# A change to a kernel

A Trainium2 kernel in raw Bass. Each change is traced through the code before it is run; then its result is given, and at the end why.

## The inputs

From the reference program:

~~~python
kernel_name = 'mk_gnn_ffn_d2_gnn_r8_8d4dd6'
~~~

The reference program's inputs, by name, type and shape:

~~~text
x: float32 [6250, 256]
src: int32 [206250]
dst: int32 [206250]
edge_attr_3: float32 [206250, 3]
L0_gnn_W: float32 [256, 256]
L0_gnn_a_src: float32 [8, 32]
L0_gnn_a_dst: float32 [8, 32]
L0_gnn_edge_W: float32 [256, 3]
L0_gnn_edge_b: float32 [256]
L0_gnn_bias: float32 [256]
L0_ffn_Wr: float32 [256, 8]
L0_ffn_br: float32 [8]
L0_ffn_ln_g: float32 [8, 256]
L0_ffn_ln_b: float32 [8, 256]
L0_ffn_W1: float32 [8, 256, 1024]
L0_ffn_b1: float32 [8, 1024]
L0_ffn_W2: float32 [8, 1024, 256]
L0_ffn_b2: float32 [8, 256]
L1_gnn_W: float32 [256, 256]
L1_gnn_attn_l: float32 [1, 8, 32]
L1_gnn_attn_r: float32 [1, 8, 32]
L1_gnn_bias: float32 [256]
L1_ffn_gate_w: float32 [256, 8]
L1_ffn_gate_b: float32 [8]
L1_ffn_w1: float32 [8, 256, 1024]
L1_ffn_b1: float32 [8, 1024]
L1_ffn_w2: float32 [8, 1024, 256]
L1_ffn_b2: float32 [8, 256]
~~~

## The kernel

This version passes the check below. Parts that the changes do not touch are left out, as marked.

~~~python
from contextlib import ExitStack
import numpy as np
import concourse.bass as bass
from concourse import mybir
F32 = mybir.dt.float32
BF16 = mybir.dt.bfloat16
I32 = mybir.dt.int32
ALU = mybir.AluOpType
ACT = mybir.ActivationFunctionType
AX_X = mybir.AxisListType.X
P = 128
N, D, E = 6250, 256, 206250
HEADS, DH = 8, 32
NT = -(-N // P)
# ... lines 15 to 24 left out
NR = P * EC // RB
CH = 4
CK = P
BE = CH * CK
UN = 6
# ... lines 30 to 40 left out
EPS = 1e-5
ROW = D + HEADS
PAIRS = 9
K_ENC = PAIRS * 4
def semaphores(nc, ctx, prefix):
    taken = []
    def retire():
        nc.clear_and_free_semaphores(taken)
        nc.all_engine_barrier()
    def sem(name):
        taken.append(nc.alloc_semaphore(prefix + name))
        return taken[-1]
    ctx.callback(retire)
    return sem
def hold(eng, sem, value, passed):
    eng.wait_ge(sem, value)
    eng.sem_inc(passed, 1)
def plan_phase(nc, io, dr):
    with ExitStack() as ctx:
        sb = lambda n, s, d: ctx.enter_context(nc.sbuf_tensor("pl_" + n, s, d))
        ps = lambda n, s: ctx.enter_context(nc.psum_tensor("pl_" + n, s, F32))
        sem = semaphores(nc, ctx, "pl_")
# ... lines 63 to 74 left out
        ident = sb("ident", [P, P], F32)
# ... lines 76 to 109 left out
        s_in, s_attr, s_pad, s_const, s_pe, s_tab = (sem(n) for n in ("in", "attr", "pad", "const", "pe", "tab"))
        s_out, s_row, s_wq, s_bt, s_rix, s_zp = (sem(n) for n in ("out", "row", "wq", "bt", "rix", "zp"))
        s_pass, s_split, s_rest, s_bl, s_grid = (sem(n) for n in ("pass", "split", "rest", "bl", "grid"))
        s_win, s_go, s_cp, s_step, s_chain, s_tile = (sem(n) for n in ("win", "go", "cp", "step", "chain", "tile"))
# ... lines 114 to 117 left out
        block = ctx.enter_context(nc.Block())
# ... lines 119 to 199 left out
        def _(act):
            act.wait_ge(s_attr, 32)
            nc.scalar.copy(part[:, 0, :, :], attr[:, :, :].rearrange("p e c -> p c e")).then_inc(s_split, 1)
            for i in range(1, 3):
                act.wait_ge(s_rest, i)
                nc.scalar.copy(part[:, i, :, :], rest[:, :, :]).then_inc(s_split, 1)
            act.wait_ge(s_pad, 7)
            act.wait_ge(s_split, 3)
            for i in range(3):
                for c in range(3):
                    act.dma_start(dr["attrp"][4 * i + c, 0:P * EC].rearrange("(p e) -> p e", p=P), part[:, i, c, :]).then_inc(s_tab, 16)
                act.dma_start(dr["attrp"][4 * i + 3, 0:P * EC].rearrange("(p e) -> p e", p=P),
                              ones[:, 0 if i == 0 else 1, :]).then_inc(s_tab, 16)
            act.dma_start(dr["attrp"][:, P * EC:EP], tail_b[:, :]).then_inc(s_tab, 16)
# ... lines 214 to 251 left out
            def done(ins):
                steps[0] += 1
                ins.then_inc(s_chain, 1)
                v.wait_ge(s_chain, steps[0])
# ... lines 256 to 379 left out
def node_phase(nc, io, dr, layer):
    first = layer == 0
    with ExitStack() as ctx:
        sb = lambda n, s, d: ctx.enter_context(nc.sbuf_tensor(f"n{layer}_" + n, s, d))
        ps = lambda n, s: ctx.enter_context(nc.psum_tensor(f"n{layer}_" + n, s, F32))
        sem = semaphores(nc, ctx, f"n{layer}_")
        U = 7
        xs = sb("xs", [P, NT, D], F32)
        st = sb("st", [P, NT, 6], F32)
        mean = sb("mean", [P, NT], F32)
        var = sb("var", [P, NT], F32)
        dif = sb("dif", [P, NT], F32)
        std = sb("std", [P, NT], F32)
        rstd = sb("rstd", [P, NT], F32)
        w_in = sb("w_in", [P, 2, D], F32)
        w = sb("w", [P, 2, D], F32)
        avec = sb("avec", [P, 2, 2], F32)
        amask = sb("amask", [P, 2, HEADS], F32)
        amat = sb("amat", [P, 2, 2 * HEADS], F32)
        ident = sb("ident", [P, P], F32)
        ncol = sb("ncol", [P, NT], F32)
        eps = sb("eps", [P, 1], F32)
        xg = sb("xg", [P, U, D], F32)
        xt = sb("xt", [P, U, 2, P], F32)
        ht = sb("ht", [P, U, P, 2], F32)
        row = sb("row", [P, U, ROW], F32)
        wcol = sb("wcol", [P, U, HEADS, 2], F32)
        ps_x = ps("ps_x", [P, 2, 512])
        ps_h = ps("ps_h", [P, 2, 512])
        ps_t = ps("ps_t", [P, 2, 512])
        ps_a = ps("ps_a", [P, 2, 512])
        s_x = [sem(f"x{c}") for c in range(U)]
        s_w, s_const, s_zero, s_stat, s_var, s_std, s_xn, s_chain = (sem(n) for n in ("w", "const", "zero", "stat", "var", "std", "xn", "chain"))
        s_wt, s_wts, s_amat, s_xt, s_xts, s_h, s_hts, s_hrow, s_a, s_acp, s_pass, s_passp, s_xg, s_pa = (
            sem(n) for n in ("wt", "wts", "amat", "xt", "xts", "h", "hts", "hrow", "a", "acp", "pass", "passp", "xg", "pa"))
        s_st = [sem(f"st{k}") for k in range(U)]
# ... lines 416 to 419 left out
        block = ctx.enter_context(nc.Block())
# ... lines 421 to 452 left out
        def _(pool):
            nc.gpsimd.memset(ident[:, :], 0.0).then_inc(s_const, 1)
            nc.gpsimd.memset(amask[:, :, :], 1.0).then_inc(s_const, 1)
            pool.wait_ge(s_const, 2)
            nc.gpsimd.affine_select(out=ident[:, :], in_=ident[:, :], compare_op=ALU.not_equal, fill=1.0, base=0,
                                    pattern=[[-1, P]], channel_multiplier=1).then_inc(s_const, 1)
            nc.gpsimd.affine_select(out=amask[:, :, :], in_=amask[:, :, :], compare_op=ALU.is_ge, fill=0.0, base=0,
                                    pattern=[[P, 2], [-DH, HEADS]], channel_multiplier=1).then_inc(s_const, 1)
            pool.wait_ge(s_const, 4)
            nc.gpsimd.affine_select(out=amask[:, :, :], in_=amask[:, :, :], compare_op=ALU.is_ge, fill=0.0, base=DH - 1,
                                    pattern=[[-P, 2], [DH, HEADS]], channel_multiplier=-1).then_inc(s_const, 1)
            nc.gpsimd.iota(ncol[:, :], pattern=[[P, NT]], base=0, channel_multiplier=1,
                           allow_small_or_imprecise_dtypes=True).then_inc(s_const, 1)
        @block.tensor
        def _(pe):
            pe.wait_ge(s_const, 6)
            pe.wait_ge(s_w, 48)
            if first:
                for o in range(2):
                    for i in range(2):
                        mm = nc.tensor.transpose(ps_x[:, i, o * P:(o + 1) * P], w_in[:, o, i * P:(i + 1) * P], ident[:, :])
# ... lines 474 to 476 left out
            def turn(i, k):
                hold(pe, s_xg, i * U + (k + 1), s_passp)
                hold(pe, s_xts, left(i, k), s_passp)
                for c in range(2):
                    mm = nc.tensor.transpose(ps_x[:, slot(k), c * P:(c + 1) * P], xg[:, k, c * P:(c + 1) * P], ident[:, :])
                mm.then_inc(s_xt, 1)
            def project(i, k):
                hold(pe, s_xts, i * U + (k + 3), s_passp)
                hold(pe, s_hrow, left(i, k), s_passp)
                hold(pe, s_hts, left(i, k), s_passp)
                for c in range(2):
                    nc.tensor.matmul(ps_h[:, slot(k), 0:D], xt[:, k, c, :], w[:, c, :], start=(c == 0), stop=(c == 1))
                for o in range(2):
                    for c in range(2):
                        mm = nc.tensor.matmul(ps_t[:, slot(k), o * P:(o + 1) * P], w[:, c, o * P:(o + 1) * P], xt[:, k, c, :],
                                              start=(c == 0), stop=(c == 1))
                mm.then_inc(s_h, 1)
            def logits(i, k):
                hold(pe, s_hts, i * U + (k + 3), s_passp)
                hold(pe, s_acp, left(i, k), s_passp)
                for o in range(2):
                    mm = nc.tensor.matmul(ps_a[:, slot(k), 0:2 * HEADS], ht[:, k, :, o], amat[:, o, :], start=(o == 0), stop=(o == 1))
                mm.then_inc(s_a, 1)
# ... lines 500 to 510 left out
        def _(act):
            if first:
                act.wait_ge(s_wt, 1)
                nc.scalar.copy(w[:, :, :], ps_x[:, 0:2, 0:D]).then_inc(s_wts, 1)
            else:
                act.wait_ge(s_w, 48)
                nc.scalar.copy(w[:, :, :], w_in[:, :, :]).then_inc(s_wts, 1)
            act.wait_ge(s_var, 1)
            nc.scalar.activation(std[:, :], var[:, :], ACT.Sqrt, bias=eps[:, 0:1]).then_inc(s_std, 1)
            act.wait_ge(s_wts, 1)
            act.sem_inc(s_xts, 2)
            act.sem_inc(s_hrow, 2)
            def copy_x(i, k):
                hold(act, s_xt, i * U + (k + 1), s_pa)
                nc.scalar.copy(xt[:, k, :, :], ps_x[:, slot(k), 0:D].rearrange("p (c n) -> p c n", c=2)).then_inc(s_xts, 1)
            def copy_h(i, k):
                hold(act, s_h, i * U + (k + 1), s_pa)
                hold(act, s_st[k], i * n_st + 16, s_pa)
                nc.scalar.copy(row[:, k, 0:D], ps_h[:, slot(k), 0:D]).then_inc(s_hrow, 1)
            with act.Fori(0, NT // U) as i:
                copy_x(i, 0)
                copy_x(i, 1)
                for k in range(U):
                    if k + 2 < U:
                        copy_x(i, k + 2)
                    copy_h(i, k)
        @block.vector
        def _(v):
            steps = [0]
            def done(ins):
                steps[0] += 1
                ins.then_inc(s_chain, 1)
                v.wait_ge(s_chain, steps[0])
            done(nc.vector.memset(eps[:, :], EPS))
            if first:
                nc.vector.memset(xs[:, NT - 1, :], 0.0).then_inc(s_zero, 1)
            v.wait_ge(s_const, 6)
            v.wait_ge(s_w, 48)
# ... lines 549 to 551 left out
            v.sem_inc(s_amat, 1)
            for c in range(U):
                v.wait_ge(s_x[c], 32 if first and c == U - 1 else 16)
                for t in range(c * U, (c + 1) * U):
                    nc.vector.bn_stats(st[:, t, :], xs[:, t, :]).then_inc(s_stat, 1)
            v.wait_ge(s_stat, NT)
# ... lines 558 to 563 left out
            v.sem_inc(s_var, 1)
            v.wait_ge(s_std, 1)
            done(nc.vector.reciprocal(rstd[:, :], std[:, :]))
            v.sem_inc(s_hts, 2)
            v.sem_inc(s_acp, 2)
            def normalise(i, k):
                t = i * U + k
                nc.vector.tensor_scalar(xg[:, k, :], xs[:, bass.ds(t, 1), :], mean[:, bass.ds(t, 1)], rstd[:, bass.ds(t, 1)],
                                        ALU.subtract, ALU.mult).then_inc(s_xg, 1)
            def copy_ht(i, k):
                hold(v, s_h, i * U + (k + 1), s_pass)
                hold(v, s_st[k], i * n_st + 16, s_pass)
                nc.vector.tensor_copy(ht[:, k, :, :], ps_t[:, slot(k), 0:D].rearrange("p (c n) -> p n c", c=2)).then_inc(s_hts, 1)
            def copy_a(i, k):
                hold(v, s_a, i * U + (k + 1), s_pass)
                nc.vector.tensor_copy(wcol[:, k, :, 0], ncol[:, bass.ds(i * U + k, 1)].to_broadcast([P, HEADS]))
                nc.vector.tensor_copy(wcol[:, k, :, 1], ps_a[:, slot(k), HEADS:2 * HEADS])
                nc.vector.tensor_copy(row[:, k, D:ROW], ps_a[:, slot(k), 0:HEADS]).then_inc(s_acp, 1)
            with v.Fori(0, NT // U) as i:
                for k in range(U):
                    normalise(i, k)
                for k in range(U):
                    copy_ht(i, k)
# ... lines 587 to 592 stand in the diff
        sb = lambda n, s, d: ctx.enter_context(nc.sbuf_tensor(f"e{layer}_" + n, s, d))
        ps = lambda n, s: ctx.enter_context(nc.psum_tensor(f"e{layer}_" + n, s, F32))
        sem = semaphores(nc, ctx, f"e{layer}_")
        ident = sb("ident", [P, P], F32)
        hmask = sb("hmask", [P, 2, HEADS], F32)
        own_i = sb("own_i", [P, HEADS], I32)
        prow_i = sb("prow_i", [P, 1], I32)
        own = sb("own", [P, HEADS], F32)
        prow = sb("prow", [P, 1], F32)
        dstb = sb("dstb", [P, UN, BE], I32)
        idx = sb("idx", [P, UN, CH], I32)
        wc = sb("wc", [P, UN, 2], F32)
        nf = sb("nf", [P, UN], F32)
        htw = sb("htw", [P, UN, WIN, 2], F32)
        at = sb("at", [K_ENC, UN, BE], BF16)
        rows = sb("rows", [P, UN, CH, ROW], F32)
# ... lines 609 to 638 left out
        s_nb, s_const, s_w, s_wp, s_we, s_init = (sem(n) for n in ("nb", "const", "w", "wp", "we", "init"))
        s_load = [sem(f"load{k}") for k in range(UN)]
        s_rows = [sem(f"rows{k}") for k in range(UN)]
        s_enc, s_relu, s_bd, s_s, s_a, s_lk, s_exp, s_t, s_pt, s_o, s_fin, s_out = (
            sem(n) for n in ("enc", "relu", "bd", "s", "a", "lk", "exp", "t", "pt", "o", "fin", "out"))
        s_rep, s_tab0 = sem("rep"), sem("tabf")
        s_nf, s_tab = ([sem(f"{n}{k}") for k in range(2)] for n in ("nf", "tab"))
        s_v, s_pv, s_pp, s_pa, s_ps, s_pg = (sem(n) for n in ("v", "pv", "pp", "pa", "ps", "pg"))
# ... lines 647 to 651 left out
        block = ctx.enter_context(nc.Block())
        @block.sync
        def _(sp):
            sp.dma_start(nbi[0:1, :], dr["nblk"][:, :]).then_inc(s_nb, 16)
            if first:
                with nc.allow_non_contiguous_dma(reason="a 256 x 3 matrix transposed, once"):
                    sp.dma_start(w_st[0:3, :], io["L0_gnn_edge_W"].rearrange("o c -> c o")).then_inc(s_w, 16)
                sp.dma_start(w_st[3:4, :], io["L0_gnn_edge_b"].rearrange("(a o) -> a o", a=1)).then_inc(s_w, 16)
# ... lines 660 to 676 left out
            def load(k, n, e):
# ... lines 678 to 680 left out
                sp.dma_start(wc[:, k, :], dr["wcol"][bass.ds(n, WIN), :].rearrange("t (h c) -> (t h) c", c=2)).then_inc(s_load[k], 16)
                if first:
                    sp.dma_start(at[:, k, :], dr["attrp"][:, bass.ds(e, BE)].unsqueeze(0).to_broadcast([3, PARTS, BE])).then_inc(s_load[k], 16)
                    sp.dma_start(htw[:, k, :, :].rearrange("p t c -> p (t c)"), dr["hT"][:, bass.ds(n * 2, 2 * WIN)]).then_inc(s_load[k], 16)
            def store(b, k, n):
                hold(sp, s_out, b * 16 + 16 * UN, s_ps)
                hold(sp, s_fin, b + 3, s_ps)
                sp.dma_start(dr["agg"][bass.ds(n, WIN), :].rearrange("t (h c) -> (t h) c", c=DH), res[:, k, :]).then_inc(s_out, 16)
# ... lines 689 to 702 left out
            steps = steps_of(sp)
# ... lines 704 to 757 left out
        def _(pe):
# ... lines 759 to 781 left out
            def turn(b, p):
                hold(pe, s_exp, b + 1, s_pp)
                hold(pe, s_pt, b + 1, s_pp)
                for j in range(CH):
                    mm = nc.tensor.transpose(ps_t[:, p, j * P:(j + 1) * P], prob[:, p, j * CK:(j + 1) * CK], ident[:, :])
                mm.then_inc(s_t, 1)
            def total(b, k, p):
                hold(pe, s_pt, b + 2, s_pp)
                hold(pe, s_fin, b + 1, s_pp)
                for j in range(CH):
                    mm = nc.tensor.matmul(ps_o[:, p, 0:D], pt[0:CK, p, j * P:(j + 1) * P], rows[0:CK, k, j, 0:D],
# ... lines 793 to 806 left out
            steps = steps_of(pe)
# ... lines 808 to 823 left out
        def _(act):
            act.sem_inc(s_relu, 1)
            act.sem_inc(s_pt, 1)
# ... lines 827 to 831 left out
            def repeat(b, k, turns, p):
# ... lines 833 to 835 left out
                nc.scalar.copy(arep[0:CK, p, :, :, :], rows[0:CK, k, :, D:ROW].unsqueeze(2).to_broadcast([CK, CH, WIN, HEADS])).then_inc(s_rep, 1)
            def copy_t(b, p):
# ... lines 838 to 840 left out
                nc.scalar.copy(pt[:, p, :], ps_t[:, p, :]).then_inc(s_pt, 1)
# ... lines 842 to 860 left out
            steps = steps_of(act)
# ... lines 862 to 872 left out
        def _(v):
# ... lines 874 to 877 left out
            nc.vector.tensor_single_scalar(prow_i[:, :], prow_i[:, :], HEADS - 1, ALU.bitwise_and).then_inc(s_init, 1)
# ... lines 879 to 884 left out
            if first:
                v.wait_ge(s_w, 32)
                nc.vector.tensor_copy(w_part[:, 0, :], w_st[:, :]).then_inc(s_init, 1)
                v.wait_ge(s_init, 8)
                nc.vector.tensor_tensor(w_rest[:, :], w_st[:, :], w_part[:, 0, :], ALU.subtract).then_inc(s_init, 1)
# ... lines 890 to 892 left out
                nc.vector.tensor_tensor(w_rest[:, :], w_rest[:, :], w_part[:, 1, :], ALU.subtract).then_inc(s_init, 1)
                v.wait_ge(s_init, 11)
                nc.vector.tensor_copy(w_part[:, 2, :], w_rest[:, :]).then_inc(s_wp, 1)
            v.sem_inc(s_a, 1)
            v.sem_inc(s_fin, 2)
            def diagonal(k, turns, p):
                hold(v, s_load[k], turns * n_load + n_load, s_pv)
                for half in range(2):
                    ins = nc.vector.tensor_tensor(bd[:, p, half, :].rearrange("p (t h) -> p t h", h=HEADS),
                                                  htw[:, k, :, half].unsqueeze(2).to_broadcast([P, WIN, HEADS]),
                                                  hmask[:, half, :].unsqueeze(1).to_broadcast([P, WIN, HEADS]), ALU.mult)
                ins.then_inc(s_bd, 1)
            FIN, SCO = 6, 6
            def counted(base):
                n = [0]
                def did(ins):
                    ins.then_inc(s_v, 1)
                    n[0] += 1
                    return base + n[0]
                return n, did
            def need(count):
                hold(v, s_v, count, s_pv)
            def masks(k, turns, p):
                hold(v, s_load[k], turns * n_load + n_load, s_pv)
                return nc.vector.tensor_scalar(mask[:, p, :], dstb[:, k, :], wc[:, k, 0:1], MASKED, ALU.not_equal, ALU.mult)
            def sums_a(b, p, k, did):
                hold(v, s_o, b + 2, s_pv)
                did(nc.vector.tensor_tensor(dia[:, :, :], ps_o[:, p, 0:D].rearrange("p (h c) -> p h c", h=HEADS),
                                            own[:, :].unsqueeze(2).to_broadcast([P, HEADS, DH]), ALU.mult))
                return did(nc.vector.scalar_tensor_tensor(den[:, 0:1], den[:, 0:1], corr[:, k:k + 1], denb[:, k:k + 1], ALU.mult, ALU.add))
            def sums_b(c_den, did):
                need(c_den)
                did(nc.vector.tensor_reduce(dg[:, :], dia[:, :, :].rearrange("p h c -> p c h"), AX_X, ALU.add))
                return did(nc.vector.tensor_scalar(den[:, 1:2], den[:, 0:1], 1e-10, None, ALU.max))
            def sums_c(c_pos, k, did):
                need(c_pos)
                did(nc.vector.reciprocal(den[:, 2:3], den[:, 1:2]))
                return did(nc.vector.scalar_tensor_tensor(acc[:, :], acc[:, :], corr[:, k:k + 1], dg[:, :], ALU.mult, ALU.add))
            def sums_d(b, c_acc, k):
                need(c_acc)
                hold(v, s_out, b * 16 + 16, s_pv)
                nc.vector.tensor_scalar(res[:, k, :], acc[:, :], den[:, 2:3], None, ALU.mult).then_inc(s_fin, 1)
            def finish(b, p, k, base):
                _, did = counted(base)
                sums_d(b, sums_c(sums_b(sums_a(b, p, k, did), did), k, did), k)
            def step(b, k, turns, p, base, sums):
                n, did = counted(base)
                kn, kp, kf = (k + 1) % UN, (k - 1) % UN, (k - 2) % UN
                inside, behind = sums and not first, sums and first
                if inside:
                    c_den = sums_a(b - 2, p, kf, did)
                did(masks(kn, turns if k + 1 < UN else turns + 1, 1 - p))
                if inside:
                    c_pos = sums_b(c_den, did)
                else:
                    need(base)
                hold(v, s_s, b + 1, s_pv)
                nc.vector.tensor_tensor_reduce(
                    out=x[:, :], in0=ps_s[:, p, :], in1=mask[:, p, :], scale=1.0, scalar=3.0 * MASKED,
                    op0=ALU.add, op1=ALU.max, accum_out=mx[:, 0:1]).then_inc(s_a, 1)
                if inside:
                    c_acc = sums_c(c_pos, kf, did)
                if behind:
                    diagonal(kn, turns if k + 1 < UN else turns + 1, 1 - p)
                hold(v, s_a, b + 2, s_pv)
                if k % HALF_UN == 0:
                    hold(v, s_nf[k // HALF_UN], turns * 16 + 16, s_pv)
                c_mx = did(nc.vector.tensor_scalar(mx[:, 1:2], mx[:, 0:1], wc[:, k, 1:2], -1.0, ALU.add, ALU.mult))
                c_z = did(nc.vector.tensor_scalar(z[:, :], x[:, :], wc[:, k, 1:2], 0.2, ALU.add, ALU.mult))
                need(c_mx)
                did(nc.vector.tensor_tensor(nmo[:, k:k + 1], negm[:, kp:kp + 1], nf[:, k:k + 1], ALU.subtract))
                c_lm = did(nc.vector.scalar_tensor_tensor(mx[:, 2:3], mx[:, 1:2], 0.2, mx[:, 1:2], ALU.mult, ALU.min))
                if inside:
                    sums_d(b - 2, c_acc, kf)
                need(c_z)
                did(nc.vector.scalar_tensor_tensor(lk[:, p, :], x[:, :], wc[:, k, 1:2], z[:, :], ALU.add, ALU.max))
                need(c_lm)
                nc.vector.scalar_tensor_tensor(negm[:, k:k + 1], mx[:, 2:3], -FLOOR, nmo[:, k:k + 1], ALU.min, ALU.min).then_inc(s_lk, 1)
                assert n[0] == SCO + (FIN if inside else 0), n
                if behind:
                    finish(b - 2, p, kf, base + SCO)
            if first:
                diagonal(0, 0, 0)
                diagonal(1, 0, 1)
            masks(0, 0, 0).then_inc(s_v, 1)
            step(0, 0, 0, 0, 1, False)
            if first:
                diagonal(2, 0, 0)
            step(1, 1, 0, 1, 1 + SCO, False)
            steps = steps_of(v)
            before = 1 + 2 * SCO
            with v.Fori(0, steps) as i:
                for q in range(UN):
                    step(i * UN + (q + 2), (q + 2) % UN, i + (q + 2) // UN, q % 2,
                         i * (UN * (FIN + SCO)) + (q * (FIN + SCO) + before), True)
            for q in range(2):
                finish(steps * UN + q, q, q, steps * (UN * (FIN + SCO)) + (before + q * FIN))
TB = 256
SUB = TB // P
EXP, FF = 8, 1024
FC = FF // P
DC = D // P
CAP = -(-(5 * N) // (4 * EXP))
R = 7
XW = D + 2
FMAX = 3.4028234e38
def max_blocks(top):
    return (top * N + EXP * (TB - 1)) // TB
def ffn_phases(nc, io, dr, layer, src, rows_in, out):
    first = layer == 0
    top = 2 if first else 1
    nblk_max = max_blocks(top)
    n_slot = (nblk_max + 4) * TB
    n_tab = nblk_max + 8
    xb = dr["xb"]
# ... lines 1008 to 1010 left out
    with ExitStack() as outer:
# ... lines 1012 to 1014 left out
        with ExitStack() as ctx:
            sb = lambda n, s, d: ctx.enter_context(nc.sbuf_tensor(f"r{layer}_" + n, s, d))
            ps = lambda n, s: ctx.enter_context(nc.psum_tensor(f"r{layer}_" + n, s, F32))
            sem = semaphores(nc, ctx, f"r{layer}_")
            ag = sb("ag", [P, 2, R, D], F32)
            bias = sb("bias", [P, D], F32)
            xs = sb("xs", [P, NT, D], F32)
            xt = sb("xt", [P, NT, XW], F32)
            slot_i = sb("slot_i", [P, 2, NT], I32)
            wgt = sb("wgt", [P, 2, NT], F32)
            st = sb("st", [P, NT, 6], F32)
            lnv = sb("lnv", [P, 5, NT], F32)
            eps = sb("eps", [P, 1], F32)
            ident = sb("ident", [P, P], F32)
# ... lines 1029 to 1032 left out
            xg = sb("xg", [P, R, D], F32)
# ... lines 1034 to 1050 left out
            ps_x = ps("ps_x", [P, 3, 512])
            ps_l = ps("ps_l", [P, 512 // EXP, EXP])
            ps_c = ps("ps_c", [P, 2, 512])
            s_x = [sem(f"x{c}") for c in range(R)]
            s_ag = [sem(f"ag{c}") for c in range(2)]
            s_w, s_const, s_zero, s_fill, s_sum, s_chain, s_stat, s_var, s_std, s_agu, s_xtn = (
                sem(n) for n in ("w", "const", "zero", "fill", "sum", "chain", "stat", "var", "std", "agu", "xtn"))
            s_xg, s_t, s_xT, s_l, s_lg, s_pick, s_cnt, s_slot, s_sc, s_pp, s_pa, s_pv, s_soft, s_exp, s_in = (
                sem(n) for n in ("xg", "t", "xT", "l", "lg", "pick", "cnt", "slot", "sc", "pp", "pa", "pv", "soft", "exp", "in"))
            s_kept, s_w1 = sem("kept"), sem("w1")
            s_top = [sem(f"top{c}") for c in range(R)]
            pslot = lambda k: k % 2 if k < R - 1 else 2
            block = ctx.enter_context(nc.Block())
            @block.sync
            def _(sp):
                def keep_rows(c):
                    sp.dma_start(rows_in[c * R * P:(c + 1) * R * P, :].rearrange("(t p) d -> p t d", p=P),
                                 xs[:, c * R:(c + 1) * R, :]).then_inc(s_kept, 16)
                sp.wait_ge(s_zero, 2)
                for c in range(R):
                    rest = N - (NT - 1) * P
                    if first and c == R - 1:
                        sp.dma_start(xs[:, c * R:NT - 1, :], src[c * R * P:(NT - 1) * P, :].rearrange("(t p) d -> p t d", p=P)).then_inc(s_x[c], 16)
                        sp.dma_start(xs[0:rest, NT - 1, :], src[(NT - 1) * P:N, :]).then_inc(s_x[c], 16)
                    else:
                        sp.dma_start(xs[:, c * R:(c + 1) * R, :],
                                     src[c * R * P:(c + 1) * R * P, :].rearrange("(t p) d -> p t d", p=P)).then_inc(s_x[c], 16)
# ... lines 1078 to 1081 left out
                    if c == 0:
                        sp.dma_start(bias[:, :], io["L0_gnn_bias" if first else "L1_gnn_bias"].partition_broadcast(P)).then_inc(s_w, 16)
                        sp.dma_start(wr[:, :, :], io[names["wr"]].rearrange("(c p) e -> p c e", p=P)).then_inc(s_w, 16)
                        sp.dma_start(br[:, :], io[names["br"]].partition_broadcast(P)).then_inc(s_w, 16)
# ... lines 1086 to 1093 left out
                sp.sem_inc(s_in, 1)
                sp.wait_ge(s_kept, 16 * (R + 1))
            @block.gpsimd
            def _(pool):
# ... lines 1098 to 1101 left out
                nc.gpsimd.affine_select(out=ident[:, :], in_=ident[:, :], compare_op=ALU.not_equal, fill=1.0, base=0,
                                        pattern=[[-1, P]], channel_multiplier=1).then_inc(s_const, 1)
                nc.gpsimd.affine_select(out=upper[:, :], in_=upper[:, :], compare_op=ALU.is_ge, fill=0.0, base=-1,
                                        pattern=[[1, P]], channel_multiplier=-1).then_inc(s_const, 1)
                nc.gpsimd.iota(iota8[:, :], pattern=[[1, EXP]], base=0, channel_multiplier=0,
                               allow_small_or_imprecise_dtypes=True).then_inc(s_const, 1)
                nc.gpsimd.iota(iotan[:, :], pattern=[[P, NT]], base=0, channel_multiplier=1,
                               allow_small_or_imprecise_dtypes=True).then_inc(s_const, 1)
                nc.gpsimd.iota(blkrow[:, :], pattern=[[1, n_tab]], base=0, channel_multiplier=0,
                               allow_small_or_imprecise_dtypes=True).then_inc(s_const, 1)
# ... lines 1112 to 1127 left out
            def _(pe):
                pe.wait_ge(s_const, 8)
                pe.wait_ge(s_w, 48)
                def turn(i, k):
                    hold(pe, s_xg, i * R + (k + 1), s_pp)
                    hold(pe, s_xT, i * R + (k + 1), s_pp)
                    for c in range(DC):
                        mm = nc.tensor.transpose(ps_x[:, pslot(k), c * P:(c + 1) * P], xg[:, k, c * P:(c + 1) * P], ident[:, :])
                    mm.then_inc(s_t, 1)
                def logits(i, k):
                    hold(pe, s_xT, i * R + (k + 3), s_pp)
                    for c in range(DC):
                        mm = nc.tensor.matmul(ps_l[:, bass.ds(i * R + k, 1), :], xT[:, k, c, :], wr[:, c, :], start=(c == 0), stop=(c == DC - 1))
                    mm.then_inc(s_l, 1)
                with pe.Fori(0, NT // R) as i:
                    turn(i, 0)
                    turn(i, 1)
                    for k in range(R):
                        if k + 2 < R:
                            turn(i, k + 2)
                        logits(i, k)
                pe.wait_ge(s_pick, 1)
                picks = pick[:, :, :].rearrange("p t e -> p (t e)")
                nc.tensor.matmul(ps_c[:, 0, 0:NT * EXP], upper[:, :], picks, start=True, stop=True)
                nc.tensor.matmul(ps_c[:, 1, 0:NT * EXP], allone[:, :], picks, start=True, stop=True).then_inc(s_cnt, 1)
            @block.scalar
            def _(act):
                act.wait_ge(s_var, 1)
                nc.scalar.activation(lnv[:, 3, :], lnv[:, 1, :], ACT.Sqrt, bias=eps[:, 0:1]).then_inc(s_std, 1)
                if first:
                    act.wait_ge(s_var, 2)
                    nc.scalar.activation(lnv[:, 3, :], lnv[:, 1, :], ACT.Sqrt, bias=eps[:, 0:1]).then_inc(s_std, 1)
                act.sem_inc(s_xT, 2)
                with act.Fori(0, NT // R) as i:
                    for k in range(R):
                        hold(act, s_t, i * R + (k + R + 1), s_pa)
                        nc.scalar.copy(xT[:, k, :, :], ps_x[:, pslot(k), 0:D].rearrange("p (c n) -> p c n", c=DC)).then_inc(s_xT, 1)
                act.wait_ge(s_soft, 1)
                nc.scalar.activation(pr[:, :, :], tmp[:, :, :], ACT.Exp).then_inc(s_exp, 1)
# ... lines 1167 to 1169 left out
                def done(ins):
                    steps[0] += 1
                    ins.then_inc(s_chain, 1)
                    v.wait_ge(s_chain, steps[0])
# ... lines 1174 to 1306 left out
        with ExitStack() as ctx:
# ... lines 1308 to 1310 left out
            ident = sb("ident", [P, P], F32)
# ... lines 1312 to 1322 left out
            wt = sb("wt", [P, 2, SUB], F32)
# ... lines 1324 to 1328 left out
            ps_x = ps("ps_x", [P, DC, TB])
            ps_h = ps("ps_h", [P, 4, 512])
            ps_y = ps("ps_y", [P, SUB, 512])
            s_const, s_t, s_xT, s_h, s_act, s_y, s_yc, s_pp, s_pa, s_pv, s_ps = (
                sem(n) for n in ("const", "t", "xT", "h", "act", "y", "yc", "pp", "pa", "pv", "ps"))
# ... lines 1334 to 1343 left out
            def _(sp):
                def load(b, k):
                    e = sp.value_load(tab_i[0:1, bass.ds(b, 1)], min_val=0, max_val=EXP - 1)
                    one = lambda name: io[name][bass.ds(e, 1)]
                    sp.dma_start(xin[:, k, :, :], xb[bass.ds(b * TB, TB), :].rearrange("(s p) d -> p s d", p=P)).then_inc(s_ldx[k], 16)
                    if first:
                        sp.dma_start(lng[:, k, :], one("L0_ffn_ln_g").rearrange("a (p c) -> (a p) c", c=DC)).then_inc(s_ldx[k], 16)
                        sp.dma_start(lnb[:, k, :], one("L0_ffn_ln_b").rearrange("a (p c) -> (a p) c", c=DC)).then_inc(s_ldx[k], 16)
                    sp.dma_start(w1[:, k, :, :], one(names["w1"]).rearrange("a (p c) f -> (a p) c f", c=DC)).then_inc(s_ldw[k], 16)
                    sp.dma_start(w2[:, k, :, :], one(names["w2"]).rearrange("a (p j) d -> (a p) j d", j=FC)).then_inc(s_ldw[k], 16)
                    sp.dma_start(b1[:, k, :], one(names["b1"]).rearrange("a (p j) -> (a p) j", j=FC)).then_inc(s_ldw[k], 16)
                    sp.dma_start(b2[:, k, :], one(names["b2"]).rearrange("a d -> (a d)").partition_broadcast(P)).then_inc(s_ldw[k], 16)
                for k in range(2):
                    load(k, k)
                pairs = sp.value_load(cnt_i[0:1, 0:1], min_val=1, max_val=(nblk_max + 1) // 2)
                with sp.Fori(0, pairs) as i:
                    for k in range(2):
                        hold(sp, s_yc, i * 2 + (k + 2), s_ps)
                        load(i * 2 + (k + 2), k)
                for k in range(2):
                    hold(sp, s_ldx[k], pairs * n_ldx + n_ldx, s_ps)
                    hold(sp, s_ldw[k], pairs * n_ldw + n_ldw, s_ps)
# ... lines 1366 to 1393 left out
            def _(pe):
                pe.wait_ge(s_const, 2)
                def turn(k):
                    for c in range(DC):
                        for s in range(SUB):
                            mm = nc.tensor.transpose(ps_x[:, c, s * P:(s + 1) * P],
                                                     xin[:, k, s, 0:D].rearrange("p (m c) -> p c m", c=DC)[:, c, :], ident[:, :])
                    mm.then_inc(s_t, 1)
# ... lines 1402 to 1404 left out
                with pe.Fori(0, pairs) as i:
                    for k in range(2):
                        hold(pe, s_ldw[k], i * n_ldw + n_ldw, s_pp)
                        hold(pe, s_xT, i * 2 + (k + 1), s_pp)
                        for j in range(FC):
                            hold(pe, s_act, i * (2 * FC) + (k * FC + j + 1), s_pp)
                            for c in range(DC):
                                mm = nc.tensor.matmul(ps_h[:, j % 4, 0:TB],
                                                      w1[:, k, c, :].rearrange("p (m j) -> p j m", j=FC)[:, j, :],
                                                      xT[:, k, c, :], start=(c == 0), stop=(c == DC - 1))
                            mm.then_inc(s_h, 1)
# ... lines 1416 to 1418 left out
                        for j in range(FC):
                            hold(pe, s_act, i * (2 * FC) + (k * FC + j + 5), s_pp)
                            for s in range(SUB):
                                mm = nc.tensor.matmul(ps_y[:, s, 0:D], hT[:, k, j, s * P:(s + 1) * P], w2[:, k, j, :],
                                                      start=(j == 0), stop=(j == FC - 1))
                        mm.then_inc(s_y, 1)
            @block.scalar
            def _(act):
                act.sem_inc(s_act, 4)
                pairs = act.value_load(cnt_i[0:1, 0:1], min_val=1, max_val=(nblk_max + 1) // 2)
                with act.Fori(0, pairs) as i:
                    for k in range(2):
                        for j in range(FC):
                            hold(act, s_h, i * (2 * FC) + (k * FC + j + 1), s_pa)
                            nc.scalar.activation(hT[:, k, j, :], ps_h[:, j % 4, 0:TB], ACT.Gelu if first else ACT.Relu,
                                                 bias=b1[:, k, j:j + 1]).then_inc(s_act, 1)
            @block.vector
            def _(v):
                def affine(k):
                    for c in range(DC):
                        if first:
                            ins = nc.vector.tensor_scalar(xT[:, k, c, :], ps_x[:, c, :], lng[:, k, c:c + 1], lnb[:, k, c:c + 1],
                                                          ALU.mult, ALU.add)
                        else:
                            ins = nc.vector.tensor_copy(xT[:, k, c, :], ps_x[:, c, :])
                    ins.then_inc(s_xT, 1)
                def rows_of(k, noted):
# ... lines 1446 to 1449 left out
                    nc.vector.tensor_copy(wt[:, k, :], xin[:, k, :, D + 1]).then_inc(s_ix, 1)
# ... lines 1451 to 1454 left out
                v.sem_inc(s_yc, 1)
# ... lines 1456 to 1460 left out
                with v.Fori(0, pairs) as i:
                    for k in range(2):
# ... lines 1463 to 1466 left out
                        for s in range(SUB):
                            ins = nc.vector.tensor_tensor(y[:, k, s, :], ps_y[:, s, 0:D], b2[:, k, :], ALU.add)
                        ins.then_inc(s_yc, 1)
                        hold(v, s_yc, i * 2 + (k + 2), s_pv)
                        hold(v, s_ix, i * 8 + (4 * k + 4), s_pv)
                        if first:
                            for s in range(SUB):
                                ins = nc.vector.tensor_scalar(y[:, k, s, :], y[:, k, s, :], wt[:, k, s:s + 1], None, ALU.mult)
                            ins.then_inc(s_add, 1)
                        else:
                            for s in range(SUB):
                                ins = nc.vector.tensor_scalar(y[:, k, s, :], y[:, k, s, :], wt[:, k, s:s + 1], None, ALU.mult)
                            ins.then_inc(s_mul, 1)
# ... lines 1480 to 1484 left out
                            for n in range(3):
                                hold(v, s_fl, i * 8 + (4 * k + n + 4), s_pv)
                                nc.vector.copy_predicated(part, flag[:, n, :, :],
                                                          bound[:, n, :].unsqueeze(1).to_broadcast([P, SUB, D])).then_inc(s_fl, 1)
                            hold(v, s_fl, i * 8 + (4 * k + 7), s_pv)
                            hold(v, s_gx[k], i * n_sc + n_sc, s_pv)
                            nc.vector.tensor_tensor(part, part, xr[:, k, :, :], ALU.add).then_inc(s_add, 1)
                        hold(v, s_free, i * 2 + (k + 2), s_pv)
                        rows_of(1 - k, i * 8 + (4 * k + 4))
def scratch(nc):
    dr = {}
    for name, shape, dt in (("pmax", [P * EC], F32), ("smin", [P * EC], F32), ("win", [WT * P, 3], F32), ("nblk", [1, 4], I32),
                            ("dstp", [EP], I32), ("srcp", [EP], I32), ("attrp", [PARTS, EP], BF16),
                            ("blk", [MAXB, 2], I32), ("blkf", [MAXB, 1], F32),
                            ("table", [NP, ROW], F32), ("wcol", [NP, 2 * HEADS], F32), ("hT", [P, 2 * NP], F32),
                            ("agg", [NP, D], F32), ("x2", [NP + TB, D], F32), ("x3", [NP + TB, D], F32),
                            ("xb", [(max_blocks(2) + 4) * TB + 2 * P, XW], F32)):
        dr[name] = nc.dram_tensor("sc_" + name, shape, dt).ap()
    return dr
def build(nc, io, out):
    dr = scratch(nc)
    plan_phase(nc, io, dr)
# ... lines 1507 to 1513 stand in the diff
        "L0_gnn_bias", "L0_ffn_Wr", "L0_ffn_br", "L0_ffn_ln_g", "L0_ffn_ln_b", "L0_ffn_W1", "L0_ffn_b1", "L0_ffn_W2",
        "L0_ffn_b2", "L1_gnn_W", "L1_gnn_attn_l", "L1_gnn_attn_r", "L1_gnn_bias", "L1_ffn_gate_w", "L1_ffn_gate_b",
        "L1_ffn_w1", "L1_ffn_b1", "L1_ffn_w2", "L1_ffn_b2"]
def kernel(**inputs):
    import concourse.bacc as _bacc
    from concourse.bass_utils import run_bass_kernel_spmd as _run
    nc = _bacc.Bacc("TRN2", target_bir_lowering=False, num_devices=1)
    arrays, io = {}, {}
    for name in _INS:
        a = np.ascontiguousarray(inputs[name])
        arrays[f"in_{name}_dram"] = a
        io[name] = nc.dram_tensor(f"in_{name}_dram", a.shape, mybir.dt.from_np(a.dtype), kind="ExternalInput").ap()
    out = nc.dram_tensor("out_0_dram", (N, D), F32, kind="ExternalOutput").ap()
    build(nc, io, out)
    r = _run(nc, [arrays], core_ids=[0])
    return r.results[0]["out_0_dram"]
~~~

## The check

Each version is built for the chip and then run in the instruction-level simulator with its race detector on. The run must end, and the outputs must be finite and agree with the reference within bounds. A version can fail by a data race, a semaphore race, a deadlock, NaN or inf, wrong values, a read of memory that it has not written, or a refusal by the build. The simulator fills memory that was never written with NaN and refuses most reads of bytes that still belong to an earlier tile.

## Change 1, to the kernel above

~~~diff
--- before.py
+++ after.py
@@ -587,6 +587,176 @@
                     if k:
                         copy_a(i, k - 1)
                 copy_a(i, U - 1)
+def node_second(nc, io, dr):
+    with ExitStack() as ctx:
+        sb = lambda n, s, d: ctx.enter_context(nc.sbuf_tensor("n1_" + n, s, d))
+        ps = lambda n, s: ctx.enter_context(nc.psum_tensor("n1_" + n, s, F32))
+        sem = semaphores(nc, ctx, "n1_")
+        U = 7
+        A = 2 * HEADS
+        xs = sb("xs", [P, NT, D], F32)
+        st = sb("st", [P, NT, 6], F32)
+        mean = sb("mean", [P, NT], F32)
+        var = sb("var", [P, NT], F32)
+        dif = sb("dif", [P, NT], F32)
+        std = sb("std", [P, NT], F32)
+        rstd = sb("rstd", [P, NT], F32)
+        w_in = sb("w_in", [P, 2, D], F32)
+        wT = sb("wT", [P, 2, D], F32)
+        w = sb("w", [P, 2, D + A], F32)
+        avec = sb("avec", [P, 2, 2], F32)
+        amask = sb("amask", [P, 2, HEADS], F32)
+        amat = sb("amat", [P, 2, A], F32)
+        ident = sb("ident", [P, P], F32)
+        ncol = sb("ncol", [P, NT], F32)
+        eps = sb("eps", [P, 1], F32)
+        xg = sb("xg", [P, U, D], F32)
+        xt = sb("xt", [P, U, 2, P], F32)
+        row = sb("row", [P, U, ROW], F32)
+        wcol = sb("wcol", [P, U, HEADS, 2], F32)
+        ps_x = ps("ps_x", [P, 2, 512])
+        ps_h = ps("ps_h", [P, 2, 512])
+        ps_w = ps("ps_w", [P, 2, 512])
+        ps_a = ps("ps_a", [P, 2, 512])
+        s_x = [sem(f"x{c}") for c in range(U)]
+        s_w, s_const, s_stat, s_var, s_std, s_chain = (sem(n) for n in ("w", "const", "stat", "var", "std", "chain"))
+        s_wt, s_wts, s_amat, s_wa, s_wfull = (sem(n) for n in ("wt", "wts", "amat", "wa", "wfull"))
+        s_xg, s_xt, s_xts, s_h, s_hrow, s_acp = (sem(n) for n in ("xg", "xt", "xts", "h", "hrow", "acp"))
+        s_st = [sem(f"st{k}") for k in range(U)]
+        block = ctx.enter_context(nc.Block())
+        @block.sync
+        def _(sp):
+            sp.dma_start(w_in[:, :, :], io["L1_gnn_W"].rearrange("(k p) n -> p k n", p=P)).then_inc(s_w, 16)
+            with nc.allow_non_contiguous_dma(reason="attention vectors as columns, once"):
+                for i, name in enumerate(("L1_gnn_attn_l", "L1_gnn_attn_r")):
+                    sp.dma_start(avec[:, :, i], io[name][0].rearrange("(k g) d -> (g d) k", k=2)).then_inc(s_w, 16)
+            for c in range(U):
+                sp.dma_start(xs[:, c * U:(c + 1) * U, :],
+                             dr["x2"][c * U * P:(c + 1) * U * P, :].rearrange("(t p) d -> p t d", p=P)).then_inc(s_x[c], 16)
+            for t in range(NT):
+                sp.wait_ge(s_hrow, t + 1)
+                sp.dma_start(dr["table"][t * P:(t + 1) * P, :], row[:, t % U, :]).then_inc(s_st[t % U], 16)
+                sp.wait_ge(s_acp, t + 1)
+                sp.dma_start(dr["wcol"][t * P:(t + 1) * P, :], wcol[:, t % U, :, :].rearrange("p h c -> p (h c)")).then_inc(s_st[t % U], 16)
+            for k in range(U):
+                sp.wait_ge(s_st[k], 32 * (NT // U))
+        @block.gpsimd
+        def _(pool):
+            nc.gpsimd.memset(ident[:, :], 0.0).then_inc(s_const, 1)
+            nc.gpsimd.memset(amask[:, :, :], 1.0).then_inc(s_const, 1)
+            pool.wait_ge(s_const, 2)
+            nc.gpsimd.affine_select(out=ident[:, :], in_=ident[:, :], compare_op=ALU.not_equal, fill=1.0, base=0,
+                                    pattern=[[-1, P]], channel_multiplier=1).then_inc(s_const, 1)
+            nc.gpsimd.affine_select(out=amask[:, :, :], in_=amask[:, :, :], compare_op=ALU.is_ge, fill=0.0, base=0,
+                                    pattern=[[P, 2], [-DH, HEADS]], channel_multiplier=1).then_inc(s_const, 1)
+            pool.wait_ge(s_const, 4)
+            nc.gpsimd.affine_select(out=amask[:, :, :], in_=amask[:, :, :], compare_op=ALU.is_ge, fill=0.0, base=DH - 1,
+                                    pattern=[[-P, 2], [DH, HEADS]], channel_multiplier=-1).then_inc(s_const, 1)
+            nc.gpsimd.iota(ncol[:, :], pattern=[[P, NT]], base=0, channel_multiplier=1,
+                           allow_small_or_imprecise_dtypes=True).then_inc(s_const, 1)
+        @block.tensor
+        def _(pe):
+            pe.wait_ge(s_const, 6)
+            pe.wait_ge(s_w, 48)
+            for o in range(2):
+                for c in range(2):
+                    mm = nc.tensor.transpose(ps_w[:, o, c * P:(c + 1) * P], w_in[:, c, o * P:(o + 1) * P], ident[:, :])
+            mm.then_inc(s_wt, 1)
+            pe.wait_ge(s_wts, 1)
+            pe.wait_ge(s_amat, 1)
+            for c in range(2):
+                for o in range(2):
+                    mm = nc.tensor.matmul(ps_a[:, c, 0:A], wT[:, o, c * P:(c + 1) * P], amat[:, o, :], start=(o == 0), stop=(o == 1))
+            mm.then_inc(s_wa, 1)
+            def turn(t):
+                pe.wait_ge(s_xg, t + 1)
+                if t >= 2:
+                    pe.wait_ge(s_xts, t - 1)
+                for c in range(2):
+                    mm = nc.tensor.transpose(ps_x[:, t % 2, c * P:(c + 1) * P], xg[:, t % U, c * P:(c + 1) * P], ident[:, :])
+                mm.then_inc(s_xt, 1)
+            def project(t):
+                pe.wait_ge(s_xts, t + 1)
+                if t >= 2:
+                    pe.wait_ge(s_hrow, t - 1)
+                    pe.wait_ge(s_acp, t - 1)
+                for c in range(2):
+                    mm = nc.tensor.matmul(ps_h[:, t % 2, 0:D + A], xt[:, t % U, c, :], w[:, c, :], start=(c == 0), stop=(c == 1))
+                mm.then_inc(s_h, 1)
+            turn(0)
+            turn(1)
+            pe.wait_ge(s_wfull, 2)
+            for t in range(NT):
+                project(t)
+                if t + 2 < NT:
+                    turn(t + 2)
+        @block.scalar
+        def _(act):
+            act.wait_ge(s_w, 48)
+            nc.scalar.copy(w[:, :, 0:D], w_in[:, :, :]).then_inc(s_wfull, 1)
+            act.wait_ge(s_wt, 1)
+            nc.scalar.copy(wT[:, :, :], ps_w[:, :, 0:D]).then_inc(s_wts, 1)
+            act.wait_ge(s_wa, 1)
+            nc.scalar.copy(w[:, :, D:D + A], ps_a[:, :, 0:A]).then_inc(s_wfull, 1)
+            act.wait_ge(s_var, 1)
+            nc.scalar.activation(std[:, :], var[:, :], ACT.Sqrt, bias=eps[:, 0:1]).then_inc(s_std, 1)
+            def copy_x(t):
+                act.wait_ge(s_xt, t + 1)
+                nc.scalar.copy(xt[:, t % U, :, :], ps_x[:, t % 2, 0:D].rearrange("p (c n) -> p c n", c=2)).then_inc(s_xts, 1)
+            def copy_h(t):
+                act.wait_ge(s_h, t + 1)
+                if t >= U:
+                    act.wait_ge(s_st[t % U], 32 * (t // U))
+                nc.scalar.copy(row[:, t % U, :], ps_h[:, t % 2, 0:ROW]).then_inc(s_hrow, 1)
+            copy_x(0)
+            copy_x(1)
+            for t in range(NT):
+                copy_h(t)
+                if t + 2 < NT:
+                    copy_x(t + 2)
+        @block.vector
+        def _(v):
+            steps = [0]
+            def done(ins):
+                steps[0] += 1
+                ins.then_inc(s_chain, 1)
+                v.wait_ge(s_chain, steps[0])
+            done(nc.vector.memset(eps[:, :], EPS))
+            v.wait_ge(s_const, 6)
+            v.wait_ge(s_w, 48)
+            for k in range(2):
+                for i in range(2):
+                    done(nc.vector.tensor_scalar(amat[:, k, i * HEADS:(i + 1) * HEADS], amask[:, k, :], avec[:, k, i:i + 1], None, ALU.mult))
+            v.sem_inc(s_amat, 1)
+            for c in range(U):
+                v.wait_ge(s_x[c], 16)
+                for t in range(c * U, (c + 1) * U):
+                    nc.vector.bn_stats(st[:, t, :], xs[:, t, :]).then_inc(s_stat, 1)
+            v.wait_ge(s_stat, NT)
+            done(nc.vector.tensor_tensor(mean[:, :], st[:, :, 1], st[:, :, 4], ALU.add))
+            done(nc.vector.tensor_scalar(mean[:, :], mean[:, :], 0.5, None, ALU.mult))
+            done(nc.vector.tensor_tensor(dif[:, :], st[:, :, 1], st[:, :, 4], ALU.subtract))
+            done(nc.vector.scalar_tensor_tensor(dif[:, :], dif[:, :], 0.25, dif[:, :], ALU.mult, ALU.mult))
+            done(nc.vector.tensor_tensor(var[:, :], st[:, :, 2], st[:, :, 5], ALU.add))
+            done(nc.vector.scalar_tensor_tensor(var[:, :], var[:, :], 1.0 / D, dif[:, :], ALU.mult, ALU.add))
+            v.sem_inc(s_var, 1)
+            v.wait_ge(s_std, 1)
+            done(nc.vector.reciprocal(rstd[:, :], std[:, :]))
+            def normalise(t):
+                nc.vector.tensor_scalar(xg[:, t % U, :], xs[:, t, :], mean[:, t:t + 1], rstd[:, t:t + 1],
+                                        ALU.subtract, ALU.mult).then_inc(s_xg, 1)
+            def copy_a(t):
+                v.wait_ge(s_h, t + 1)
+                if t >= U:
+                    v.wait_ge(s_st[t % U], 32 * (t // U))
+                nc.vector.tensor_copy(wcol[:, t % U, :, 0], ncol[:, t:t + 1].to_broadcast([P, HEADS]))
+                nc.vector.tensor_copy(wcol[:, t % U, :, 1], ps_h[:, t % 2, ROW:D + A]).then_inc(s_acp, 1)
+            for t in range(U):
+                normalise(t)
+            for t in range(NT):
+                copy_a(t)
+                if t + U < NT:
+                    normalise(t + U)
 def edge_phase(nc, io, dr, layer):
     first = layer == 0
     with ExitStack() as ctx:
@@ -1507,7 +1677,7 @@
     node_phase(nc, io, dr, 0)
     edge_phase(nc, io, dr, 0)
     ffn_phases(nc, io, dr, 0, io["x"], dr["x2"], dr["x2"])
-    node_phase(nc, io, dr, 1)
+    node_second(nc, io, dr)
     edge_phase(nc, io, dr, 1)
     ffn_phases(nc, io, dr, 1, dr["x2"], dr["x3"], out)
 _INS = ["x", "src", "dst", "edge_attr_3", "L0_gnn_W", "L0_gnn_a_src", "L0_gnn_a_dst", "L0_gnn_edge_W", "L0_gnn_edge_b",
~~~

### Trace

1. Hunks in order.
 - Hunk 1 adds `node_second`: SBUF buffers under the prefix `n1_`, four PSUM tensors `ps_x`, `ps_h`, `ps_w`, `ps_a` of `[P, 2, 512]`, 31 semaphores, and static loops over `NT` = 49 tiles with `U` = 7 slots. The 16 attention columns are folded into `w` as columns 256 to 271, so one accumulation group in `ps_h` gives both h and the logits.
 - Hunk 2 calls `node_second(nc, io, dr)` in place of `node_phase(nc, io, dr, 1)`.

2. Space. Each PSUM tensor takes 2 × 2 KiB per partition, so the four fill exactly 8 banks. Index 0 and index 1 of each are separate banks. `xs` is 50176 bytes per partition, `xg` and `xt` 7168 each, `row` 7392, and the rest is around 10 KB. The sum is near 82 KB of about 208 KiB. Semaphores number 7 + 6 + 5 + 6 + 7 = 31, against 36 in the replaced phase.

3. Folded weights. `w_in[p, c, n]` holds W[128c+p, n]. The transpose puts W[128c+p, 128o+n] at `ps_w[n, o, 128c+p]`, and ScalarE copies that to `wT`. The matmul with `wT[:, o, c*P:(c+1)*P]` and `amat[:, o, :]` sums over n and o, giving (W a)[128c+p]. It lands in `ps_a[:, c, 0:A]` and goes to `w[:, c, D:D+A]`. Then x(Wa) = (xW)a, so the algebra holds in fp32. The moving width is 272, within one bank's 512. Each group in `ps_a` begins with `start=(o == 0)` in its own bank.

4. Column order. `row` takes `ps_h` 0:264, that is h and the first eight logits. `wcol[..., 1]` takes `ROW:D + A` = 264:272, eight values. The old code took `ps_a` 0:8 for `row` and 8:16 for `wcol`, the same assignment. `hT` is not written here, but edge layer 1 loads `htw` only under `if first`. The old sync block is left out, so its exact extra stores cannot be compared. `table` and `wcol` persist from layer 0.

5. Start-up: can it lock? PE waits `s_const` 6 and `s_w` 48, increments `s_wt`, then needs `s_wts` and `s_amat`. ScalarE gives `s_wts` after `s_wt`. VectorE gives `s_amat` before any statistics. `s_wa` follows, then `s_wfull` reaches 2. ScalarE next waits `s_var`, which VectorE posts without needing PE. `s_std` then allows `normalise` 0 to 6, and PE's `turn(0)` needs `s_xg` 1. No cycle appears.

6. Steady loop. At t=0, `project(0)` needs `s_xts` 1, then `turn(2)` needs `s_xg` 3 and `s_xts` 1. ScalarE does `copy_h(0)` on `s_h` 1, then `copy_x(2)` on `s_xt` 3. At t=7, `project(7)` needs `s_xts` 8, `s_hrow` 6, `s_acp` 6, so both readers of `ps_h[:, 1]` for tile 5 are finished. At t=48 it needs 49, 47, 47, with no further turn. All counts are reachable.

7. Slot reuse. Does `normalise(7)` overwrite `xg[:, 0]` too early? It follows `copy_a(0)`, which waits `s_h` 1. `project(0)` needed `s_xts` 1, hence `turn(0)` finished. Does `copy_x(7)` overwrite `xt[:, 0]`? It waits `s_xt` 8 from `turn(7)`, issued behind `project(0)`. The Trainium skill's TensorE page says matmuls complete in program order, which closes it. `ps_x[:, t % 2]` is guarded by `s_xts` ≥ t-1.

8. Stores. `row` and `wcol` of tile t both increment `s_st[t % 7]`. At t=7 both ScalarE and VectorE wait 32. Could the row 7 store supply part of that 32? It needs `s_hrow` 8, and `copy_h(7)` itself waited for 32, which only the complete row 0 and wcol 0 stores can make. VectorE's later wait may see 48, yet 32 was already genuine. At t=14 the value is 64 by the same argument. The final wait is 32 × 7 = 224 for each slot, the full total. No ambiguous increment results.

9. Operands and constants. `eps` passes through `done`, then `s_var`, before Sqrt. `rstd` passes through `done` before `normalise`. The statistics chain waits on each result. `x2` tiles 0 to 48 are loaded, and the router's `s_kept` stores cover the same 49 tiles earlier.

10. Who reads `ps_h`? `project(t)` ends with one `mm.then_inc(s_h, 1)`. ScalarE runs `act.wait_ge(s_h, t + 1)` and reads `ps_h[:, t % 2, 0:ROW]`. VectorE runs `v.wait_ge(s_h, t + 1)` and reads `ps_h[:, t % 2, ROW:D + A]`. Both ranges lie in the same 2 KiB bank, over all four quadrants. Columns are disjoint and nobody writes, but does anything order these two reads?

11. Following t=0: VectorE has finished seven `normalise` instructions and comes to `copy_a(0)`, while ScalarE comes to `copy_h(0)`. Both are released by `s_h` = 1. No ScalarE line in the loop waits on `s_acp`, and no VectorE line waits on `s_hrow`. PE's waits for these two semaphores guard its next write only. VectorE first copies `ncol` to `wcol`, a short delay and not an order, and ScalarE's 264-column read can still be under way. The pair recurs for every t up to 48.

12. The old phase kept one reader per bank: ScalarE read `ps_h`, VectorE read `ps_t` and `ps_a`. The Trainium skill's PSUM page counts two engines on one bank and quadrant at the same time as a collision, reads against reads and disjoint columns included, with wrong data for colliding readers. The merging of logits into `ps_h` makes exactly this pair.

13. Weighing. Algebra, slots, counts and space close. The remaining fault is the unordered ScalarE and VectorE reads of the bank `ps_h[:, t % 2]`, first at t=0. Its weight depends on the checker treating two reads as a bank conflict. If it looks only at overlapping bytes with a writer, nothing else found would stop the version. The forecast is a PSUM bank conflict, held with moderate confidence.

Verdict before the run: it fails with a data race (chance of passing: 47 in 100).

### Result

The version failed with a data race.

~~~text
PsumBankConflict: PSUM bank conflict (core 0): Activation READ(n1_ps_h) and the earlier DVE READ(n1_ps_h) both use PSUM bank 2, partitions 0-31, and nothing orders them: the earlier instruction is DVE instruction #9379 and engine Activation is only synchronized with DVE instructions through #9372.
Prior Instruction I-6734 : DVE TensorCopy out=[dt.float32@n1_wcol_set+1:[[112, 128], [2, 8]]] in=[dt.float32@n1_ps_h_set+264:[[1024, 128], [1, 8]]]  update:S[n1_acp]++1
Current Instruction I-6404 : ACT TensorCopy wait:S[n1_h]>=1 out=[dt.float32@n1_row_set:[[1848, 128], [1, 264]]] in=[dt.float32@n1_ps_h_set:[[1024, 128], [1, 264]]]  update:S[n1_hrow]++1
~~~

## Trying a fix

Steps 10 to 12 found it: DVE instruction #9379 (I-6734) reads `n1_ps_h` from column 264 and Activation's I-6404 reads columns 0 to 263 of the same bank 2, both released by `s_h`. `copy_a` must also wait for `copy_h`'s completion through `s_hrow`.

~~~diff
--- before.py
+++ after.py
@@ -748,4 +748,5 @@
             def copy_a(t):
                 v.wait_ge(s_h, t + 1)
+                v.wait_ge(s_hrow, t + 1)
                 if t >= U:
                     v.wait_ge(s_st[t % U], 32 * (t // U))
~~~

`s_hrow` reaches t + 1 when ScalarE's read of tile t ends, so VectorE reads the bank second. PE's waits on both counts still guard its reuse. No cycle forms: `copy_h(t)` needs `s_h` and only stores of tile t - 7, whose `s_acp` comes from an earlier `copy_a`. Counts and space stay unchanged. What remains is a hidden semaphore fault or fp32 rounding of the folded logits; both look unlikely. Chance of passing: 86 in 100.

The patched version passed the check.

The run confirms that the added `s_hrow` wait orders the pair and that nothing hidden behind it fails the check; the patched version was not run on a chip. It cures the fault and keeps the folded weights. It gives up the overlap of the two reads, and of the `ncol` copy with ScalarE's read, since the wait stands before that copy. `ps_x`, `ps_w` and `ps_a` have ScalarE as sole reader, so no other place needs mending.

## Why change 1 failed

The deciding rule comes from the message and from the Trainium skill's PSUM page: two engines on one bank and quadrant must be ordered, even for two reads of disjoint columns.

In the old phase ScalarE read `ps_h` and VectorE read `ps_t` and `ps_a`, which are separate banks.

No chip run was made, but the page reports an error and wrong read data, as measured, when such reads overlap.

The trace in hindsight. The forecast was right, though it still gave the version a chance of 47 in 100 of passing. Steps 10 and 11 decided it and hold. The result settles the doubt in step 13: the checker does report two reads as a bank conflict. Recounted and correct: 31 semaphores, 81700 bytes of SBUF, the waits 49, 47 and 47, and 224 at the end. Step 4 noted that the old sync block is left out. Step 9 rested on left-out `keep_rows` calls for its claim about the 49 tiles, since only the definition and the wait on `16 * (R + 1)` are printed. The patched version passed with the folded columns unchanged, which agrees with step 3.

To carry over. When a change merges two matmul results into one PSUM bank, list every engine that then reads or writes the bank in the same 32-partition quadrant. For each pair of accesses from two different engines, find the wait, direct or through other engines, that orders them, even when they read disjoint columns and neither writes.
